# A change to a kernel

A Trainium2 kernel in raw Bass for eight cores. Each change is traced through the code before it is run; then its result is given, and at the end why.

## The inputs

From the reference program:

~~~python
kernel_name = 'mk_flamingo_gated_d1_seqx_r8_4e82dc'
~~~

The reference program's inputs, by name, type and shape, before any split over the cores:

~~~text
x: float32 [128, 64, 128]
ctx_1024: float32 [128, 64, 128]
mask_BxS2_bf1: bool [128, 64]
g_xattn: float32 [1]
g_ffn: float32 [1]
L0_xattn_gm: float32 [128]
L0_xattn_bm: float32 [128]
L0_xattn_gl: float32 [128]
L0_xattn_bl: float32 [128]
L0_xattn_Wq: float32 [128, 1024]
L0_xattn_Wk: float32 [128, 1024]
L0_xattn_Wv: float32 [128, 1024]
L0_xattn_Wo: float32 [1024, 128]
L0_ffn_U1: float32 [128, 32]
L0_ffn_V1: float32 [32, 512]
L0_ffn_b1: float32 [512]
L0_ffn_U2: float32 [512, 32]
L0_ffn_V2: float32 [32, 128]
L0_ffn_b2: float32 [128]
~~~

## The kernel

This version passes the check below. Parts that the changes do not touch are left out, as marked.

~~~python
from contextlib import ExitStack
import numpy as np
import concourse.bass as bass
from concourse import mybir
F32 = mybir.dt.float32
F32R = mybir.dt.float32r
BF16 = mybir.dt.bfloat16
U8 = mybir.dt.uint8
ALU = mybir.AluOpType
ACT = mybir.ActivationFunctionType
AX_X = mybir.AxisListType.X
NCORES = 8
P = 128
EPS = 1e-5
MASKED = 3.0e38
WARMING = 15
KEPT_WARM = 2
THIRDS = 3
FIRST = 1
GM, BM, GL, BL, G_XATTN, G_FFN, B1 = 0, 1, 2, 3, 4, 5, 6
GAMMA, BETA, B2 = 0, 1, 2
def flamingo_gated_block(
    nc: bass.Bass,
    kv_in: bass.AP,
    x_in: bass.AP,
    mask: bass.AP,
    wqkT: bass.AP,
    wvT: bass.AP,
    wo: bass.AP,
    cols: bass.AP,
    rows: bass.AP,
    u1: bass.AP,
    v1: bass.AP,
    u2: bass.AP,
    v2: bass.AP,
    out: bass.AP,
):
    NG, _, GB, D = kv_in.shape
    NB = NG * GB
    F = mask.shape[0] // NB
    Q = P - F
    KV = F + Q
    NC = 2 * wqkT.shape[3]
    H = 2 * NC
    DH = P // 2
    R3, DFF = v1.shape
    FC, RANK = u2.shape[1:]
    GT = GB * Q
    TG = GT // P
    HB = NC // 2
    W2 = H * Q // 2
    SCALE = float(DH) ** -0.5
    N_COLS, N_ROWS = cols.shape[1], rows.shape[1]
    assert D == P and Q == DH and W2 == 512 and 2 * GT == 512 and FC == 4 and NG == 4 and TG == 2
    assert R3 == THIRDS * RANK and FC * RANK == P
    def wait(eng, sem, count):
        if count > 0:
            eng.wait_ge(sem, count)
    with ExitStack() as stack:
        def sb(name, shape, dt=F32):
            return stack.enter_context(nc.sbuf_tensor(name, shape, dt))
        def sem(name):
            return stack.enter_context(nc.semaphore(name))
        w_qk = sb("w_qk", [P, 2, NC, D])
        w_vo = sb("w_vo", [P, 2, NC, D])
        raw = sb("raw", [P, NB, D])
        x1 = sb("x1", [P, NB // 2, D])
        kv = sb("kv", [P, 2, GB, D])
        kv_hi = sb("kv_hi", [P, 2, GB, D], F32R)
        kv_lo = sb("kv_lo", [P, 2, GB, D], F32R)
        kvT = sb("kvT", [P, 2, GB, KV])
        latT_hi = sb("latT_hi", [P, 2, GB, Q], F32R)
        latT_lo = sb("latT_lo", [P, 2, GB, Q], F32R)
        a_hi = sb("a_hi", [P, H, D], F32R)
        a_lo = sb("a_lo", [P, H, D], F32R)
        b_hi = sb("b_hi", [P, H, D], F32R)
# ... lines 77 to 93 left out
        b2_gated = sb("b2_gated", [P, D])
        mask_u8 = sb("mask_u8", [P, NB, F], U8)
        mask_add = sb("mask_add", [P, NB, F])
        tanh_g = sb("tanh_g", [P, 2])
        gelu_table = sb("gelu_table", [P, 1])
        var_mul = sb("var_mul", [P, 1])
        var_add = sb("var_add", [P, 1])
        kv_st = sb("kv_st", [P, 2, GB, 6])
        kv_mv = sb("kv_mv", [P, 2, GB, 2])
        kv_w = sb("kv_w", [P, 2, GB])
        kv_r = sb("kv_r", [P, 2, GB])
        x1_st = sb("x1_st", [P, 2, TG, 6])
        x1_mv = sb("x1_mv", [P, 2, TG, 2])
# ... lines 107 to 116 left out
        pt_first = x1[:, :, :].rearrange("p t d -> p (t d)")
        fin = raw[:, 0:NB // 2, :]
        ones = tT[:, 1, 0, 0:4, :].rearrange("p h q -> p (h q)").bitcast(BF16)
        xT_hi = a_lo[:, 0:2 * TG, :].rearrange("p (e t) d -> p e (t d)", e=2)
        xT_lo = a_lo[:, 2 * TG:4 * TG, :].rearrange("p (e t) d -> p e (t d)", e=2)
        r_stack = a_lo[0:R3, 4 * TG:6 * TG, :].rearrange("p (e t) d -> p e (t d)", e=2)
        b_sum = (raw[:, NB // 2:NB // 2 + 4, :], raw[:, NB // 2 + 4:NB // 2 + 8, :], kv[:, 1, :, :], kvT[:, 0, :, :])
        u_last = tT[:, 0, :, :, :].rearrange("p b h q -> p (b h q)").rearrange("p (h b q) -> p h b q", h=H, b=GB)
        s_sb = kv[:, 0, :, :].rearrange("p (e t) d -> p e (t d)", e=2)
        r_mid, r_end = slice(RANK, 2 * RANK), slice(2 * RANK, R3)
        def of_unit(tile, n):
            return tile[:, 4 * n:4 * (n + 1), :]
        def tiles_of(i):
            first = TG * i if i < NG - 1 else TG * (NG - 1) + i - (NG - 1)
            return range(first, first + (TG if i < NG - 1 else 1))
        def in_pair(i):
            first = tiles_of(i)[0] % TG
            return min(i, NG - 1) % 2, slice(first, first + len(tiles_of(i)))
        def by_head(bank):
            return bank[:, :].rearrange("p (c d) -> p c d", d=D)
        bank = [stack.enter_context(nc.psum_tensor(f"bank{n}", [P, 512], F32)) for n in range(8)]
        sc_bank, tr_bank, u_bank, t_bank, y_bank = bank[0:2], bank[2:4], bank[4:6], bank[6], bank[7]
        FOLD_A = bank[0:4]
        T0_BANKS = [bank[n] for n in (4, 5, 6, 7)]
        T0_ON_ACT = (0, 2, 4, 5, 6)
        KVT_BANKS = [t_bank, tr_bank[0], y_bank, t_bank]
        FOLD_B = [bank[n] for n in (4, 5, 7, 5)]
        XT_BANKS = [t_bank, t_bank, t_bank, y_bank, y_bank]
        YN_BANKS = [t_bank, t_bank, y_bank]
        Y_LAST = bank[0:2]
        H_BANKS = [(bank[n], bank[n + 1]) for n in (2, 2, 2, 0)]
        s_bank = bank[4]
        O_BANKS = [bank[n] for n in (5, 5, 5, 5, 6)]
        raw_in = [sem(f"raw_in{n}") for n in range(3)]
        wqk_in = [sem(f"wqk_in{n}") for n in range(2)]
        wvo_in = sem("wvo_in")
        cols_in = sem("cols_in")
        rows_in = sem("rows_in")
        mask_in = sem("mask_in")
        ffn_w_in = sem("ffn_w_in")
        x_in_done = sem("x_in_done")
        ones_done = sem("ones_done")
        ident_zero = sem("ident_zero")
        ident_done = sem("ident_done")
        var_consts = sem("var_consts")
        gates_done = sem("gates_done")
        b2_done = sem("b2_done")
        mask_done = sem("mask_done")
        ln_stats = sem("ln_stats")
        ln_mean_var = sem("ln_mean_var")
        ln_var = sem("ln_var")
        ln_rstd = sem("ln_rstd")
        z_done = sem("z_done")
        kv_scaled = sem("kv_scaled")
        kv_done = sem("kv_done")
        kv_hi_done = sem("kv_hi_done")
        kv_lo_done = sem("kv_lo_done")
        kvT_done = sem("kvT_done")
        kvT_out = sem("kvT_out")
        latT_hi_done = sem("latT_hi_done")
        latT_lo_done = sem("latT_lo_done")
        fold_a = sem("fold_a")
        a_hi_done = sem("a_hi_done")
        a_lo_done = sem("a_lo_done")
        fold_b = sem("fold_b")
        b_hi_done = sem("b_hi_done")
        b_lo_done = sem("b_lo_done")
        t0_done = sem("t0_done")
        t0_out_act = sem("t0_out_act")
        t0_out_dve = sem("t0_out_dve")
        t_done = sem("t_done")
        t_out = sem("t_out")
        scores_done = sem("scores_done")
        masked = sem("masked")
        max_done = sem("max_done")
        exp_done = sem("exp_done")
        rsum_done = sem("rsum_done")
        probs_done = sem("probs_done")
        pT_done = sem("pT_done")
        pT_hi_done = sem("pT_hi_done")
        pT_lo_done = sem("pT_lo_done")
        u_done = sem("u_done")
        u_hi_done = sem("u_hi_done")
        u_lo_done = sem("u_lo_done")
        y_done = sem("y_done")
        yT_out = sem("yT_out")
        y_nat = sem("y_nat")
        b_sum_done = sem("b_sum_done")
        y_last_done = sem("y_last_done")
        x1_done = sem("x1_done")
        x1_stats = sem("x1_stats")
        x1_mean_var = sem("x1_mean_var")
        x1_var = sem("x1_var")
        x1_rstd = sem("x1_rstd")
        half_done = sem("half_done")
        xhat_done = sem("xhat_done")
        x1_b2_done = sem("x1_b2_done")
        xT_done = sem("xT_done")
        xT_hi_done = sem("xT_hi_done")
        xT_lo_done = sem("xT_lo_done")
        ffn_hi_done = sem("ffn_hi_done")
        ffn_lo_done = sem("ffn_lo_done")
        r_done = sem("r_done")
        r_hi_done = sem("r_hi_done")
        r_lo_done = sem("r_lo_done")
        h_done = sem("h_done")
        s_done = sem("s_done")
        s_out = sem("s_out")
        gelu_done = sem("gelu_done")
        o_done = sem("o_done")
        fin_done = sem("fin_done")
        stored = sem("stored")
        RAW_OF = (0, 1, 2, 2)
        block = stack.enter_context(nc.Block())
        @block.sync
        def _(sp):
            sp.dma_start(raw[:, 0:GB, :], kv_in[0]).then_inc(raw_in[0], 16)
            sp.dma_start(col[:, :], cols).then_inc(cols_in, 16)
            sp.dma_start(w_qk[:, :, NC // 2:NC, :], wqkT[1]).then_inc(wqk_in[1], 16)
            sp.dma_start(raw[:, GB:2 * GB, :], kv_in[1]).then_inc(raw_in[1], 16)
            for i, w in enumerate((wvT, wo)):
                sp.dma_start(w_vo[:, i, :, :], w).then_inc(wvo_in, 16)
            sp.dma_start(raw[:, 2 * GB:NB, :].rearrange("p (g b) d -> p g b d", b=GB),
                         kv_in[2:NG].rearrange("g p b d -> p g b d")).then_inc(raw_in[2], 16)
            sp.wait_ge(fold_a, 4)
            for dst, src in ((u1_sb[:, :], u1), (v1_sb, v1), (u2_sb[:, :, :], u2), (v2_sb[:, :], v2)):
                sp.dma_start(dst, src).then_inc(ffn_w_in, 16)
            sp.wait_ge(u_done, 2 * FIRST)
            sp.dma_start(x1[:, :, :], x_in).then_inc(x_in_done, 16)
            for i in range(NG + 1):
                tiles = slice(tiles_of(i)[0], tiles_of(i)[-1] + 1)
                sp.wait_ge(fin_done, i + 1)
                sp.dma_start(out[:, tiles, :], fin[:, tiles, :]).then_inc(stored, 16)
            sp.wait_ge(stored, 16 * (NG + 1))
        @block.tensor
        def _(pe):
            def split3(dst, w_hi, w_lo, m_hi, m_lo, first=True, last=True):
                pe.matmul(dst, w_hi, m_hi, start=first, stop=False)
                pe.matmul(dst, w_hi, m_lo, start=False, stop=False)
                return pe.matmul(dst, w_lo, m_hi, start=False, stop=last)
            def fold(dst, n, j, left, right):
                c, rows_of = 4 * (n // 2) + j, slice(DH * (n % 2), DH * (n % 2 + 1))
                return pe.matmul(dst[:, j * P:(j + 1) * P], left[rows_of, c, :], right[rows_of, c, :],
                                 start=True, stop=True)
            def kv_transposes(g):
                pe.wait_ge(z_done, g + 1)
                if g == 0:
                    pe.wait_ge(ident_done, 1)
                if g == 1:
                    pe.wait_ge(a_lo_done, 3)
                elif g == 2:
                    pe.wait_ge(b_lo_done, 4)
                elif g == 3:
                    pe.wait_ge(t_out, NC * (g - 1))
                for b in range(GB):
                    mm = pe.transpose(KVT_BANKS[g][:, b * P:(b + 1) * P], raw[:, GB * g + b, :], ident[:, :])
                mm.then_inc(kvT_done, 1)
            def t_pair(dst, g, p):
                for n in range(2):
                    h = 2 * p + n
                    mm = split3(dst[:, n * GT:(n + 1) * GT], a_hi[:, h, :], a_lo[:, h, :],
                                latT_hi[:, g % 2, :, :].rearrange("p b q -> p (b q)"),
                                latT_lo[:, g % 2, :, :].rearrange("p b q -> p (b q)"))
                return mm
            def t_first(p):
                if p == 0:
                    pe.wait_ge(latT_lo_done, 1)
                if p % 2 == 0:
                    pe.wait_ge(a_lo_done, p // 2 + 1)
                if p == 2:
                    pe.wait_ge(kvT_out, 2)
                elif p >= 4:
                    pe.wait_ge(t0_out_act if p % 2 == 0 else t0_out_dve, (p - 4) // 2 + 1)
                t_pair(T0_BANKS[p % 4], 0, p).then_inc(t0_done, 1)
            def scores(s, h):
                g, k = s // GB, s % GB
                if g == 0:
                    if k == 0:
                        pe.wait_ge(t0_out_act, 2 if h == 0 else len(T0_ON_ACT))
                        pe.wait_ge(t0_out_dve, 2 if h == 0 else NC - len(T0_ON_ACT))
                elif k == 0 and h == 0:
                    pe.wait_ge(t_out, NC * g)
                wait(pe, exp_done, 2 * (s - 1) + h + 1)
                for n in range(HB):
# ... lines 301 to 305 left out
            def t_beside(g, p):
                if p == 0:
# ... lines 308 to 310 left out
                    elif g == 2:
                        pe.wait_ge(t_out, NC)
                    else:
                        pe.wait_ge(kvT_out, 2 * g + 2)
                else:
                    pe.wait_ge(t_out, NC * (g - 1) + p)
                    if p == NC - 2:
                        wait(pe, x1_done, g - 2)
                t_pair(t_bank, g, p).then_inc(t_done, 1)
            def u_half(s, h):
                e, b = s // GB % 2, s % GB
                if s == 0 and h == 0:
                    pe.wait_ge(kv_done, 1)
                elif h == 0 and (s == FIRST or b == 0):
                    pe.wait_ge(kv_lo_done, s // GB + 1)
                pe.wait_ge(pT_lo_done, 2 * s + h + 1)
                if s == 0:
                    pe.wait_ge(b_lo_done, 4 if h else 1)
                wait(pe, u_lo_done if s <= NB - GB else u_hi_done, 2 * (s - 1) + h + 1)
                half = slice(h * W2, (h + 1) * W2)
                if s < FIRST:
                    mm = pe.matmul(u_bank[h][:, :], kv[:, 0, b, :], pt_first[:, half], start=True, stop=True)
                else:
                    mm = split3(u_bank[h][:, :], kv_hi[:, e, b, :], kv_lo[:, e, b, :], pt_hi[:, half], pt_lo[:, half])
                mm.then_inc(u_done, 1)
            def p_transposes(s, h):
                if s == 0 and h == 0:
                    pe.wait_ge(kvT_out, 4)
                wait(pe, pT_lo_done, 2 * (s - 1) + h + 1)
                pe.wait_ge(probs_done, 2 * s + h + 1)
                for n in range(HB):
                    mm = pe.transpose(tr_bank[h][:, n * P:(n + 1) * P], probs[:, s % 2, HB * h + n, :], ident[:, :])
                mm.then_inc(pT_done, 1)
            def y_quarter(g, c):
                if c == 0:
                    wait(pe, yT_out, g)
                    if g == 0:
                        pe.wait_ge(b_lo_done, 4)
                        pe.wait_ge(kvT_out, 6)
                pe.wait_ge(u_lo_done, 2 * GB * (g + 1) - (1 if c < 2 else 0))
                for h in range(H // 4 * c, H // 4 * (c + 1)):
                    mm = split3(y_bank[:, 0:GT], b_hi[:, h, :], b_lo[:, h, :],
# ... lines 353 to 357 left out
            def y_transposes(g):
                pe.wait_ge(yT_out, g + 1)
                if g == 0:
                    pe.wait_ge(t_out, NC * (g + 2) + 6)
                elif g == 1:
                    pe.wait_ge(xT_lo_done, 1)
                for t in range(TG):
                    mm = pe.transpose(YN_BANKS[g][:, t * P:(t + 1) * P], yT[:, t * P:(t + 1) * P], ident[:, :])
                mm.then_inc(y_nat, 1)
            def y_last(t, n):
                pe.wait_ge(u_hi_done, 2 * (NB - GB + 2 * (t + 1)) - 1 + n)
                if n == 0:
                    pe.wait_ge(exp_done, 2 * NB - 1 + t)
                    pe.wait_ge(b_sum_done, 4)
                for h in range(H // 2 * n, H // 2 * (n + 1)):
                    mm = pe.matmul(Y_LAST[t][:, 0:D],
                                   u_last[:, h, 2 * t:2 * t + 2, :].rearrange("p b q -> p (b q)"), b_sum[h // 4][:, h % 4, :],
                                   start=(h == 0), stop=(h == H - 1))
                if n == 1:
                    mm.then_inc(y_last_done, 1)
            def x_transposes(i):
                pe.wait_ge(xhat_done, i + 1)
                if i == 0:
                    pe.wait_ge(t_out, NC * (NG - 1))
                elif i < NG - 1:
                    pe.wait_ge(r_lo_done, i)
                elif i == NG:
                    pe.wait_ge(xT_lo_done, NG)
                for tile in tiles_of(i):
                    t = tile % TG
                    mm = pe.transpose(XT_BANKS[i][:, t * P:(t + 1) * P], xhat[:, tile, :], ident[:, :])
                mm.then_inc(xT_done, 1)
            def r_product(g):
                if g == 0:
                    pe.wait_ge(ffn_lo_done, 2)
                    pe.wait_ge(x1_done, 2)
                pe.wait_ge(xT_lo_done, g + 1 if g < NG - 1 else NG + 1)
                split3(XT_BANKS[g][0:R3, GT:2 * GT], u1_hi[:, :], u1_lo[:, :], xT_hi[:, g % 2, :],
                       xT_lo[:, g % 2, :]).then_inc(r_done, 1)
            def h_half(g, n):
                if n == 0:
                    pe.wait_ge(r_lo_done, g + 1)
                if g == 0:
                    pe.wait_ge(pT_lo_done, 2 * NB - 1 + n)
                elif g == 3:
                    pe.wait_ge(x1_done, NG + n)
                else:
                    pe.wait_ge(gelu_done, FC * (g - 1) + 2 * (n + 1))
                for i in range(2):
# ... lines 407 to 410 left out
            def s_product(g):
                pe.wait_ge(gelu_done, FC * (g + 1))
                if g == 0:
                    pe.wait_ge(u_hi_done, 2 * NB - 1)
                else:
                    pe.wait_ge(s_out, g)
                for c in range(FC):
                    mm = pe.matmul(s_bank[c * RANK:(c + 1) * RANK, 0:GT], u2_sb[:, c, :], gelu[:, g % 2, c, :],
                                   start=True, stop=True)
                mm.then_inc(s_done, 1)
            def ffn_out(i):
                pe.wait_ge(s_out, i + 1)
                if i == 0:
                    pe.wait_ge(u_hi_done, 2 * NB)
                elif i < NG:
                    pe.wait_ge(fin_done, i)
                for tile in tiles_of(i):
                    t = tile % TG
                    mm = pe.matmul(O_BANKS[i][:, t * P:(t + 1) * P], s_sb[:, in_pair(i)[0], t * P:(t + 1) * P],
                                   v2_sb[:, :], start=True, stop=True)
                mm.then_inc(o_done, 1)
            def b_fold(m):
                if m == 0:
                    pe.wait_ge(wvo_in, 32)
                    pe.wait_ge(t0_out_act, 4)
                else:
                    pe.wait_ge(b_lo_done, 2)
                    pe.wait_ge(t0_out_dve, NC - len(T0_ON_ACT))
                for j in range(4):
                    for n in (2 * m, 2 * m + 1):
                        mm = fold(FOLD_B[n], n, j, w_vo[:, 0, :, :], w_vo[:, 1, :, :])
                        if j == 3:
                            mm.then_inc(fold_b, 1)
            def a_fold(m):
                pe.wait_ge(wqk_in[m], 16)
                for j in range(4):
                    for n in (2 * m, 2 * m + 1):
                        mm = fold(FOLD_A[n], n, j, w_qk[:, 0, :, :], w_qk[:, 1, :, :])
                        if j == 3:
                            mm.then_inc(fold_a, 1)
            def keep_warm(n):
                for _ in range(n):
                    pe.matmul(y_bank[:, :], ones[:, 0:P], ones[:, :], start=True, stop=True)
# ... lines 454 to 638 left out
        def _(act):
            def kvT_rows(g):
                return KVT_BANKS[g][:, :].rearrange("p (b f) -> p b f", b=GB)
            def latents(g):
                e = g % 2
                wait(act, scores_done, 2 * GB * (g - 1))
                if g == 0:
                    act.wait_ge(cols_in, 16)
                act.wait_ge(kvT_done, g + 1)
                act.activation(latT_hi[:, e, :, :], kvT_rows(g)[:, :, F:KV], ACT.Identity, scale=col[:, GL:GL + 1],
                               bias=col[:, BL:BL + 1]).then_inc(latT_hi_done, 1)
                act.activation(kvT[:, e, :, F:KV], kvT_rows(g)[:, :, F:KV], ACT.Identity, scale=col[:, GL:GL + 1],
                               bias=col[:, BL:BL + 1]).then_inc(kvT_out, 1)
            def context(g):
                act.activation(kvT[:, g % 2, :, 0:F], kvT_rows(g)[:, :, 0:F], ACT.Identity, scale=col[:, GM:GM + 1],
                               bias=col[:, BM:BM + 1]).then_inc(kvT_out, 1)
            def a_hi_part(n):
                act.wait_ge(fold_a, n + 1)
                act.activation(of_unit(a_hi, n), by_head(FOLD_A[n]), ACT.Copy, scale=SCALE).then_inc(a_hi_done, 1)
            def t_to_sbuf(src, e, p):
                return act.activation(tT[:, e, :, 2 * p:2 * p + 2, :].rearrange("p b h q -> p h b q"),
                                      src[:, :].rearrange("p (h b q) -> p h b q", h=2, b=GB), ACT.Copy)
            def t_first(p):
                act.wait_ge(t0_done, p + 1)
                t_to_sbuf(T0_BANKS[p % 4], 0, p).then_inc(t0_out_act, 1)
            def t_beside(g, p):
                if p == 0:
                    wait(act, scores_done, 2 * GB * (g - 1))
                act.wait_ge(t_done, NC * (g - 1) + p + 1)
                t_to_sbuf(t_bank, g % 2, p).then_inc(t_out, 1)
            def exp_half(s, h):
                e = s % 2
                act.wait_ge(max_done, 2 * s + h + 1)
                wait(act, pT_done, 2 * (s - 2) + h + 1)
                for n in range(HB):
                    c = HB * h + n
                    mm = act.activation(probs[:, e, c, :], sc_bank[h][:, n * P:(n + 1) * P], ACT.Exp,
                                        bias=neg_max[:, e, c:c + 1], accum_out=sums[:, e, c:c + 1])
                mm.then_inc(exp_done, 1)
            def pt_hi_half(s, h):
                wait(act, u_done, 2 * (s - 1) + h + 1)
                act.wait_ge(pT_done, 2 * s + h + 1)
                act.activation(pt_hi[:, h * W2:(h + 1) * W2], tr_bank[h][:, :], ACT.Copy).then_inc(pT_hi_done, 1)
            def u_hi_half(s, h):
                if s == 2 * GB and h == 0:
                    act.wait_ge(y_done, 1)
                if s == NB - GB and h == 0:
                    act.wait_ge(scores_done, 2 * (NB - GB))
                act.wait_ge(u_done, 2 * s + h + 1)
                heads = slice(H // 2 * h, H // 2 * (h + 1))
                dst = u_hi[:, s // GB % 2, heads, s % GB, :] if s < NB - GB else u_last[:, heads, s % GB, :]
                act.activation(dst, u_bank[h][:, :].rearrange("p (h q) -> p h q", q=Q), ACT.Copy).then_inc(u_hi_done, 1)
            def y_to_sbuf(g):
                act.wait_ge(y_done, g + 1)
                wait(act, y_nat, g)
                act.activation(yT[:, :], y_bank[:, 0:GT], ACT.Copy).then_inc(yT_out, 1)
            def b_hi_part(n):
                act.wait_ge(fold_b, n + 1)
                act.activation(of_unit(b_hi, n), by_head(FOLD_B[n]), ACT.Copy).then_inc(b_hi_done, 1)
            def xT_hi_part(i):
                e, t = in_pair(i)
                cols_of = slice(t.start * P, t.stop * P)
                act.wait_ge(xT_done, i + 1)
                act.activation(xT_hi[:, e, cols_of], XT_BANKS[i][:, cols_of], ACT.Copy).then_inc(xT_hi_done, 1)
            def r_hi_part(g):
                act.wait_ge(r_done, g + 1)
                act.activation(r_stack[:, g % 2, :], XT_BANKS[g][0:R3, GT:2 * GT], ACT.Copy).then_inc(r_hi_done, 1)
            def load_exp_table():
                act.wait_ge(half_done, 1)
                act.activation(gelu_table[:, :], minus_half[:, 0:1], ACT.Tanh)
            def gates():
                act.wait_ge(cols_in, 16)
                act.activation(tanh_g[:, :], col[:, G_XATTN:G_FFN + 1], ACT.Tanh).then_inc(gates_done, 1)
            def load_gelu_table():
                act.activation(gelu_table[:, :], tanh_g[:, 0:1], ACT.Gelu_apprx_tanh)
            def gelu_chunk(g, c):
                if c % 2 == 0:
                    act.wait_ge(h_done, 2 * g + c // 2 + 1)
                if c == 0:
                    wait(act, s_done, g - 1)
                act.activation(gelu[:, g % 2, c, :], H_BANKS[g][c // 2][:, (c % 2) * GT:(c % 2 + 1) * GT],
                               ACT.Gelu_apprx_tanh, bias=col[:, B1 + c:B1 + c + 1]).then_inc(gelu_done, 1)
            act.dma_start(w_qk[:, :, 0:NC // 2, :], wqkT[0]).then_inc(wqk_in[0], 16)
            act.dma_start(mask_u8[:, :, :].rearrange("p b f -> p (b f)"),
                          mask.partition_broadcast(P)).then_inc(mask_in, 16)
            act.dma_start(row[:, :, :], rows).then_inc(rows_in, 16)
            load_exp_table()
            a_hi_part(0)
            latents(0)
            context(0)
            a_hi_part(1)
            a_hi_part(2)
            a_hi_part(3)
            t_first(0)
            t_first(2)
            t_first(4)
            t_first(5)
            t_first(6)
            exp_half(0, 0)
            b_hi_part(0)
            b_hi_part(1)
            latents(1)
            context(1)
            exp_half(0, 1)
            b_hi_part(2)
            t_beside(1, 0)
            exp_half(1, 0)
            t_beside(1, 1)
            exp_half(1, 1)
            b_hi_part(3)
            t_beside(1, 2)
            exp_half(2, 0)
            t_beside(1, 3)
            exp_half(2, 1)
            t_beside(1, 4)
            u_hi_half(0, 0)
            u_hi_half(0, 1)
            pt_hi_half(1, 0)
            t_beside(1, 5)
            pt_hi_half(1, 1)
            exp_half(3, 0)
# ... lines 760 to 863 left out
            xT_hi_part(1)
            pt_hi_half(15, 0)
            u_hi_half(14, 0)
            y_to_sbuf(2)
            u_hi_half(14, 1)
            pt_hi_half(15, 1)
            u_hi_half(15, 0)
            u_hi_half(15, 1)
            r_hi_part(1)
            load_gelu_table()
            gelu_chunk(0, 0)
            gelu_chunk(0, 1)
            gelu_chunk(0, 2)
            gelu_chunk(0, 3)
            xT_hi_part(2)
            xT_hi_part(3)
            gelu_chunk(1, 0)
            gelu_chunk(1, 1)
            r_hi_part(2)
            xT_hi_part(4)
            gelu_chunk(1, 2)
            gelu_chunk(1, 3)
            r_hi_part(3)
            gelu_chunk(2, 0)
            gelu_chunk(2, 1)
            gelu_chunk(2, 2)
            gelu_chunk(2, 3)
            gelu_chunk(3, 0)
            gelu_chunk(3, 1)
            gelu_chunk(3, 2)
            gelu_chunk(3, 3)
        @block.vector
        def _(dve):
            def statistics(g):
                dve.wait_ge(raw_in[RAW_OF[g]], 16)
                for b in range(GB):
                    mm = dve.bn_stats(kv_st[:, g % 2, b, :], raw[:, GB * g + b, :])
                mm.then_inc(ln_stats, 1)
            def mean_var(g):
                dve.wait_ge(ln_stats, g + 1)
                for b in range(GB):
                    mm = dve.bn_aggr(kv_mv[:, g % 2, b, :], kv_st[:, g % 2, b, :])
                mm.then_inc(ln_mean_var, 1)
            def variance(g):
                dve.wait_ge(ln_mean_var, g + 1)
                dve.tensor_scalar(kv_w[:, g % 2, :], kv_mv[:, g % 2, :, 1], var_mul[:, 0:1], var_add[:, 0:1],
                                  ALU.mult, ALU.add).then_inc(ln_var, 1)
            def standardise(g):
                e = g % 2
                dve.wait_ge(ln_rstd, g + 1)
                for b in range(GB):
                    mm = dve.tensor_scalar(raw[:, GB * g + b, :], raw[:, GB * g + b, :], kv_mv[:, e, b, 0:1],
                                           kv_r[:, e, b:b + 1], ALU.subtract, ALU.mult)
                mm.then_inc(z_done, 1)
            def lat_lo(g):
                dve.wait_ge(kvT_out, 2 * g + 1)
                dve.tensor_tensor(latT_lo[:, g % 2, :, :], kvT[:, g % 2, :, F:KV], latT_hi[:, g % 2, :, :].bitcast(F32),
                                  ALU.subtract).then_inc(latT_lo_done, 1)
            def a_lo_part(n):
                dve.wait_ge(a_hi_done, n + 1)
                dve.scalar_tensor_tensor(of_unit(a_lo, n), by_head(FOLD_A[n]), SCALE, of_unit(a_hi, n).bitcast(F32),
                                         ALU.mult, ALU.subtract).then_inc(a_lo_done, 1)
            def b_lo_part(n):
                dve.wait_ge(b_hi_done, n + 1)
                dve.tensor_tensor(of_unit(b_lo, n), by_head(FOLD_B[n]), of_unit(b_hi, n).bitcast(F32),
                                  ALU.subtract).then_inc(b_lo_done, 1)
            def t_first(p):
                dve.wait_ge(t0_done, p + 1)
                dve.tensor_copy(tT[:, 0, :, 2 * p:2 * p + 2, :].rearrange("p b h q -> p h b q"),
                                T0_BANKS[p % 4][:, :].rearrange("p (h b q) -> p h b q", h=2, b=GB)
                                ).then_inc(t0_out_dve, 1)
            def mask_half(s, h):
                if s == 0:
                    dve.wait_ge(mask_done, 1)
                dve.wait_ge(scores_done, 2 * s + h + 1)
                v = sc_bank[h][:, :].rearrange("p (n f) -> p n f", n=HB)[:, :, 0:F]
                dve.tensor_tensor(v, v, mask_add[:, s, :].unsqueeze(1).to_broadcast([P, HB, F]),
                                  ALU.add).then_inc(masked, 1)
            def max_half(s, h):
                dve.wait_ge(masked, 2 * s + h + 1)
                dve.tensor_reduce(neg_max[:, s % 2, HB * h:HB * (h + 1)],
                                  sc_bank[h][:, :].rearrange("p (n f) -> p n f", n=HB), AX_X, ALU.max,
                                  negate=True).then_inc(max_done, 1)
            def rsum_half(s, h):
                dve.wait_ge(exp_done, 2 * s + h + 1)
                half = slice(HB * h, HB * (h + 1))
                dve.reciprocal(rsum[:, s % 2, half], sums[:, s % 2, half]).then_inc(rsum_done, 1)
            def pt_half(s, h):
                wait(dve, u_done, 2 * (s - 1) + h + 1)
                dve.wait_ge(pT_done, 2 * s + h + 1)
                dve.tensor_copy(pt_first[:, h * W2:(h + 1) * W2], tr_bank[h][:, :]).then_inc(pT_lo_done, 1)
            def pt_lo_half(s, h):
                half = slice(h * W2, (h + 1) * W2)
                dve.wait_ge(pT_hi_done, 2 * (s - FIRST) + h + 1)
                dve.tensor_tensor(pt_lo[:, half], tr_bank[h][:, :], pt_hi[:, half].bitcast(F32),
                                  ALU.subtract).then_inc(pT_lo_done, 1)
            def u_lo_half(s, h):
                e, b, heads = s // GB % 2, s % GB, slice(H // 2 * h, H // 2 * (h + 1))
                dve.wait_ge(u_hi_done, 2 * s + h + 1)
                dve.tensor_tensor(u_lo[:, e, heads, b, :], u_bank[h][:, :].rearrange("p (h q) -> p h q", q=Q),
                                  u_hi[:, e, heads, b, :].bitcast(F32), ALU.subtract).then_inc(u_lo_done, 1)
            def add_attention(i):
                tiles = slice(tiles_of(i)[0], tiles_of(i)[-1] + 1)
                if i < NG - 1:
                    dve.wait_ge(y_nat, i + 1)
                    y = YN_BANKS[i][:, 0:GT]
                else:
                    dve.wait_ge(y_last_done, i - (NG - 1) + 1)
                    y = Y_LAST[i - (NG - 1)][:, 0:D]
# ... lines 973 to 975 left out
                dve.scalar_tensor_tensor(x1[:, tiles, :], y.rearrange("p (t d) -> p t d", d=D), tanh_g[:, 0:1],
                                         x1[:, tiles, :], ALU.mult, ALU.add).then_inc(x1_done, 1)
            def x1_statistics(i):
                dve.wait_ge(x1_done, i + 1)
                for tile in tiles_of(i):
                    mm = dve.bn_stats(x1_st[:, in_pair(i)[0], tile % TG, :], x1[:, tile, :])
                mm.then_inc(x1_stats, 1)
            def x1_mean(i):
                dve.wait_ge(x1_stats, i + 1)
                for tile in tiles_of(i):
                    e = in_pair(i)[0]
                    mm = dve.bn_aggr(x1_mv[:, e, tile % TG, :], x1_st[:, e, tile % TG, :])
                mm.then_inc(x1_mean_var, 1)
            def x1_variance(i):
                e, t = in_pair(i)
                dve.wait_ge(x1_mean_var, i + 1)
                dve.tensor_scalar(x1_w[:, e, t], x1_mv[:, e, t, 1], EPS, None, ALU.add).then_inc(x1_var, 1)
            def x1_normalised(i):
                dve.wait_ge(x1_rstd, i + 1)
                for tile in tiles_of(i):
                    e, t = in_pair(i)[0], tile % TG
                    mm = dve.tensor_scalar(xhat[:, tile, :], x1[:, tile, :], x1_mv[:, e, t, 0:1],
                                           x1_r[:, e, t:t + 1], ALU.subtract, ALU.mult)
                mm.then_inc(xhat_done, 1)
            def xT_lo_part(i):
                e, t = in_pair(i)
                cols_of = slice(t.start * P, t.stop * P)
                dve.wait_ge(xT_hi_done, i + 1)
                dve.tensor_tensor(xT_lo[:, e, cols_of], XT_BANKS[i][:, cols_of], xT_hi[:, e, cols_of].bitcast(F32),
                                  ALU.subtract).then_inc(xT_lo_done, 1)
            def ffn_lo():
                dve.wait_ge(ffn_hi_done, 1)
                dve.tensor_tensor(u1_lo[:, :], u1_sb[:, :], u1_hi[:, :].bitcast(F32),
                                   ALU.subtract).then_inc(ffn_lo_done, 1)
                dve.tensor_tensor(v1_stack[r_end, :], v1_sb[r_end, :], v1_stack[r_end, :].bitcast(F32),
                                   ALU.subtract).then_inc(ffn_lo_done, 1)
            def r_lo_part(g):
                dve.wait_ge(r_hi_done, g + 1)
                dve.tensor_tensor(r_stack[r_mid, g % 2, :], XT_BANKS[g][r_mid, GT:2 * GT],
                                  r_stack[r_mid, g % 2, :].bitcast(F32), ALU.subtract).then_inc(r_lo_done, 1)
            def s_to_sbuf(i):
                e, t = in_pair(i)
                cols_of = slice(t.start * P, t.stop * P)
                dve.wait_ge(s_done, min(i, NG - 1) + 1)
                wait(dve, o_done, min(i, NG - 1) - 1)
                dve.tensor_copy(s_sb[:, e, cols_of], s_bank[:, cols_of]).then_inc(s_out, 1)
            def finish(i):
                t = in_pair(i)[1]
                tiles = slice(tiles_of(i)[0], tiles_of(i)[-1] + 1)
                dve.wait_ge(o_done, i + 1)
                dve.wait_ge(x1_b2_done, min(i, NG - 1) + 1)
                o = O_BANKS[i][:, t.start * P:t.stop * P]
                dve.scalar_tensor_tensor(fin[:, tiles, :], o.rearrange("p (t d) -> p t d", d=D), tanh_g[:, 1:2],
                                         x1_b2[:, tiles, :], ALU.mult, ALU.add).then_inc(fin_done, 1)
            dve.memset(ones[:, :], 1.0).then_inc(ones_done, 1)
            dve.memset(var_mul[0:F, :], 1.0)
# ... lines 1032 to 1238 left out
            x1_variance(2)
            x1_variance(3)
            r_lo_part(1)
            x1_normalised(2)
            x1_normalised(3)
            add_attention(4)
            x1_statistics(4)
            x1_mean(4)
            x1_variance(4)
            xT_lo_part(2)
            xT_lo_part(3)
            x1_normalised(4)
            s_to_sbuf(0)
            xT_lo_part(4)
            r_lo_part(2)
            finish(0)
            r_lo_part(3)
            s_to_sbuf(1)
            finish(1)
            s_to_sbuf(2)
            s_to_sbuf(3)
            s_to_sbuf(4)
            finish(2)
            finish(3)
            finish(4)
        @block.gpsimd
        def _(pool):
            def norm_half(s, h):
                pool.wait_ge(rsum_done, 2 * s + h + 1)
                v = probs[:, s % 2, HB * h:HB * (h + 1), :]
                pool.tensor_tensor(v, v, rsum[:, s % 2, HB * h:HB * (h + 1)].unsqueeze(2).to_broadcast([P, HB, KV]),
                                   ALU.mult).then_inc(probs_done, 1)
            def scale_rows(g):
                if g == 0:
                    pool.wait_ge(rows_in, 16)
                pool.wait_ge(z_done, g + 1)
                if g == 2:
                    pool.wait_ge(u_done, 2 * FIRST)
                if g >= 2:
                    pool.wait_ge(kv_lo_done, g - 1)
                pool.tensor_tensor(kv[:, g % 2, :, :], raw[:, GB * g:GB * (g + 1), :],
                                   row[:, GAMMA:GAMMA + 1, :].to_broadcast([P, GB, D]), ALU.mult).then_inc(kv_scaled, 1)
            def shift_rows(g):
                pool.wait_ge(kv_scaled, g + 1)
                pool.tensor_tensor(kv[:, g % 2, :, :], kv[:, g % 2, :, :],
                                   row[:, BETA:BETA + 1, :].to_broadcast([P, GB, D]), ALU.add).then_inc(kv_done, 1)
            def rows_hi(g):
                pool.wait_ge(kv_done, g + 1)
                wait(pool, u_done, 2 * GB * (g - 1))
                pool.tensor_copy(kv_hi[:, g % 2, :, :], kv[:, g % 2, :, :]).then_inc(kv_hi_done, 1)
            def rows_lo(g):
                pool.wait_ge(kv_hi_done, g + 1)
                pool.tensor_tensor(kv_lo[:, g % 2, :, :], kv[:, g % 2, :, :], kv_hi[:, g % 2, :, :].bitcast(F32),
                                   ALU.subtract).then_inc(kv_lo_done, 1)
            def x1_with_b2(g):
                tiles = slice(TG * g, TG * (g + 1))
                if g == 0:
                    pool.wait_ge(b2_done, 1)
                pool.wait_ge(x1_done, g + 1 if g < NG - 1 else NG + 1)
                pool.tensor_tensor(x1_b2[:, tiles, :], x1[:, tiles, :],
                                   b2_gated[:, :].unsqueeze(1).to_broadcast([P, TG, D]), ALU.add).then_inc(x1_b2_done, 1)
            def rstd(g):
                if g == 0:
                    pool.wait_ge(half_done, 1)
                pool.wait_ge(ln_var, g + 1)
                pool.tensor_tensor(kv_r[:, g % 2, :], kv_w[:, g % 2, :], minus_half[:, :], ALU.pow).then_inc(ln_rstd, 1)
            def mask_rows():
                pool.wait_ge(mask_in, 16)
                pool.tensor_scalar(mask_add[:, :, :].rearrange("p b f -> p (b f)"),
                                   mask_u8[:, :, :].rearrange("p b f -> p (b f)"), -1.0, MASKED, ALU.add,
                                   ALU.mult).then_inc(mask_done, 1)
            def b2_gate():
                pool.wait_ge(gates_done, 1)
                pool.wait_ge(rows_in, 16)
                pool.tensor_scalar(b2_gated[:, :], row[:, B2, :], tanh_g[:, 1:2], None, ALU.mult).then_inc(b2_done, 1)
            def ffn_hi():
                pool.wait_ge(ffn_w_in, 64)
                pool.tensor_copy(u1_hi[:, :], u1_sb[:, :])
                pool.tensor_copy(v1_stack[:, :], v1_sb).then_inc(ffn_hi_done, 1)
            def x1_scale(i):
                e, t = in_pair(i)
                pool.wait_ge(x1_var, i + 1)
                pool.tensor_tensor(x1_r[:, e, t], x1_w[:, e, t], minus_half[:, t], ALU.pow).then_inc(x1_rstd, 1)
            def b_sum_part(n):
                heads = slice(4 * n, 4 * (n + 1))
                if n == 0:
                    pool.wait_ge(kvT_done, NG)
                    pool.wait_ge(kv_scaled, NG)
                    pool.wait_ge(b_lo_done, 4)
                elif n == 2:
                    pool.wait_ge(kv_lo_done, NG)
                elif n == 3:
                    pool.wait_ge(scores_done, 2 * (NB - GB))
                pool.tensor_tensor(b_sum[n], b_hi[:, heads, :].bitcast(F32), b_lo[:, heads, :].bitcast(F32),
                                   ALU.add).then_inc(b_sum_done, 1)
            pool.memset(minus_half[:, :], -0.5).then_inc(half_done, 1)
            pool.memset(ident[:, :], 0.0).then_inc(ident_zero, 1)
            pool.wait_ge(ident_zero, 1)
            pool.affine_select(out=ident[:, :], in_=ident[:, :], compare_op=ALU.not_equal, fill=1.0, base=0,
                               pattern=[[-1, P]], channel_multiplier=1).then_inc(ident_done, 1)
            rstd(0)
            mask_rows()
            rstd(1)
            scale_rows(0)
            norm_half(0, 0)
            shift_rows(0)
            norm_half(0, 1)
            rstd(2)
            norm_half(1, 0)
            norm_half(1, 1)
            norm_half(2, 0)
            rows_hi(0)
            rows_lo(0)
            scale_rows(1)
            norm_half(2, 1)
            norm_half(3, 0)
            norm_half(3, 1)
            norm_half(4, 0)
            shift_rows(1)
            norm_half(4, 1)
            norm_half(5, 0)
            rows_hi(1)
            rows_lo(1)
            scale_rows(2)
            shift_rows(2)
            norm_half(5, 1)
            rstd(3)
            norm_half(6, 0)
            norm_half(6, 1)
            rows_hi(2)
            norm_half(7, 0)
            scale_rows(3)
            norm_half(7, 1)
            b_sum_part(0)
            b_sum_part(1)
            ffn_hi()
            norm_half(8, 0)
            norm_half(8, 1)
# ... lines 1377 to 1405 left out
            x1_scale(4)
def kernel(x, ctx_1024, mask_BxS2_bf1, g_xattn, g_ffn, L0_xattn_gm, L0_xattn_bm, L0_xattn_gl, L0_xattn_bl,
           L0_xattn_Wq, L0_xattn_Wk, L0_xattn_Wv, L0_xattn_Wo, L0_ffn_U1, L0_ffn_V1, L0_ffn_b1, L0_ffn_U2,
           L0_ffn_V2, L0_ffn_b2):
    import concourse.bacc as bacc
    from concourse.bass_utils import run_bass_kernel_spmd
    x, ctx, mask = np.asarray(x), np.asarray(ctx_1024), np.asarray(mask_BxS2_bf1)
    B, Q, D = x.shape
    F = ctx.shape[1]
    NB = B // NCORES
    def by_pair_of_heads(w):
        return np.ascontiguousarray(np.asarray(w).reshape(-1, 2, 4, P // 2, D).transpose(1, 3, 0, 2, 4).reshape(P, -1, D))
    def in_halves(*ws):
        return np.ascontiguousarray(np.stack([by_pair_of_heads(w).reshape(P, 2, -1, D) for w in ws]).transpose(2, 1, 0, 3, 4))
    def down(v, n=P):
        return np.broadcast_to(np.asarray(v).reshape(1, -1), (n, np.asarray(v).size))
    cols = np.concatenate([np.asarray(v).reshape(-1, P).T for v in (L0_xattn_gm, L0_xattn_bm, L0_xattn_gl, L0_xattn_bl)]
                          + [down(g_xattn), down(g_ffn), np.asarray(L0_ffn_b1).reshape(-1, P).T], axis=1)
    rows = np.stack([np.concatenate([down(L0_xattn_gm, F), down(L0_xattn_gl, Q)]),
                     np.concatenate([down(L0_xattn_bm, F), down(L0_xattn_bl, Q)]), down(L0_ffn_b2)], axis=1)
    u1, u2 = np.asarray(L0_ffn_U1), np.asarray(L0_ffn_U2)
    shared = {
        "wqkT": in_halves(np.asarray(L0_xattn_Wq).T, np.asarray(L0_xattn_Wk).T),
        "wvT": by_pair_of_heads(np.asarray(L0_xattn_Wv).T), "wo": by_pair_of_heads(L0_xattn_Wo),
        "cols": np.ascontiguousarray(cols), "rows": np.ascontiguousarray(rows),
        "u1": np.tile(u1, (1, THIRDS)), "v1": np.tile(np.asarray(L0_ffn_V1), (THIRDS, 1)),
        "u2": np.ascontiguousarray(u2.reshape(-1, P, u2.shape[1]).transpose(1, 0, 2)),
        "v2": np.tile(np.asarray(L0_ffn_V2), (u2.shape[0] // P, 1)),
    }
    maps = []
    for c in range(NCORES):
        mine = slice(NB * c, NB * (c + 1))
        keys = np.concatenate([ctx[mine], x[mine]], axis=1)
        maps.append({
            "kv_in": np.ascontiguousarray(keys.reshape(-1, 4, P, D).transpose(0, 2, 1, 3)),
            "x_in": np.ascontiguousarray(x[mine].reshape(NB // 2, 2 * Q, D).transpose(1, 0, 2)),
            "mask": np.ascontiguousarray(mask[mine]).view(np.uint8).reshape(-1),
        } | shared)
    nc = bacc.Bacc("TRN2", target_bir_lowering=False)
    names = ["kv_in", "x_in", "mask", "wqkT", "wvT", "wo", "cols", "rows", "u1", "v1", "u2", "v2"]
    args = [nc.dram_tensor(n, maps[0][n].shape, mybir.dt.from_np(maps[0][n].dtype), kind="ExternalInput").ap()
            for n in names]
    out = nc.dram_tensor("out", maps[0]["x_in"].shape, F32, kind="ExternalOutput").ap()
    flamingo_gated_block(nc, *args, out)
    r = run_bass_kernel_spmd(nc, maps, core_ids=list(range(NCORES)))
    return np.concatenate([r.results[c]["out"].transpose(1, 0, 2).reshape(NB, Q, D) for c in range(NCORES)], axis=0)
~~~

## The check

Each version is built for the chip and then run in the instruction-level simulator with its race detector on. The run must end, and the outputs must be finite and agree with the reference within bounds. A version can fail by a data race, a semaphore race, a deadlock, NaN or inf, wrong values, a read of memory that it has not written, or a refusal by the build. The simulator fills memory that was never written with NaN and refuses most reads of bytes that still belong to an earlier tile.

## Change 1, to the kernel above

~~~diff
--- before.py
+++ after.py
@@ -37,7 +37,7 @@
 ):
     NG, _, GB, D = kv_in.shape
     NB = NG * GB
-    F = mask.shape[0] // NB
+    F = mask.shape[1] // NB
     Q = P - F
     KV = F + Q
     NC = 2 * wqkT.shape[3]
@@ -167,6 +167,8 @@
         ln_var = sem("ln_var")
         ln_rstd = sem("ln_rstd")
         z_done = sem("z_done")
+        raw_late_in = sem("raw_late_in")
+        z_late_done = sem("z_late_done")
         kv_scaled = sem("kv_scaled")
         kv_done = sem("kv_done")
         kv_hi_done = sem("kv_hi_done")
@@ -230,7 +232,8 @@
         block = stack.enter_context(nc.Block())
         @block.sync
         def _(sp):
-            sp.dma_start(raw[:, 0:GB, :], kv_in[0]).then_inc(raw_in[0], 16)
+            sp.dma_start(raw[:, 0:2, :], kv_in[0][:, 0:2, :]).then_inc(raw_in[0], 16)
+            sp.dma_start(raw[:, 2:GB, :], kv_in[0][:, 2:GB, :]).then_inc(raw_late_in, 16)
             sp.dma_start(col[:, :], cols).then_inc(cols_in, 16)
             sp.dma_start(w_qk[:, :, NC // 2:NC, :], wqkT[1]).then_inc(wqk_in[1], 16)
             sp.dma_start(raw[:, GB:2 * GB, :], kv_in[1]).then_inc(raw_in[1], 16)
@@ -261,6 +264,7 @@
             def kv_transposes(g):
                 pe.wait_ge(z_done, g + 1)
                 if g == 0:
+                    pe.wait_ge(z_late_done, 1)
                     pe.wait_ge(ident_done, 1)
                 if g == 1:
                     pe.wait_ge(a_lo_done, 3)
@@ -720,7 +724,7 @@
                                ACT.Gelu_apprx_tanh, bias=col[:, B1 + c:B1 + c + 1]).then_inc(gelu_done, 1)
             act.dma_start(w_qk[:, :, 0:NC // 2, :], wqkT[0]).then_inc(wqk_in[0], 16)
             act.dma_start(mask_u8[:, :, :].rearrange("p b f -> p (b f)"),
-                          mask.partition_broadcast(P)).then_inc(mask_in, 16)
+                          mask).then_inc(mask_in, 16)
             act.dma_start(row[:, :, :], rows).then_inc(rows_in, 16)
             load_exp_table()
             a_hi_part(0)
@@ -897,6 +901,8 @@
             def statistics(g):
                 dve.wait_ge(raw_in[RAW_OF[g]], 16)
                 for b in range(GB):
+                    if g == 0 and b == 2:
+                        dve.wait_ge(raw_late_in, 16)
                     mm = dve.bn_stats(kv_st[:, g % 2, b, :], raw[:, GB * g + b, :])
                 mm.then_inc(ln_stats, 1)
             def mean_var(g):
@@ -911,7 +917,7 @@
             def standardise(g):
                 e = g % 2
                 dve.wait_ge(ln_rstd, g + 1)
-                for b in range(GB):
+                for b in range(2 if g == 0 else GB):
                     mm = dve.tensor_scalar(raw[:, GB * g + b, :], raw[:, GB * g + b, :], kv_mv[:, e, b, 0:1],
                                            kv_r[:, e, b:b + 1], ALU.subtract, ALU.mult)
                 mm.then_inc(z_done, 1)
@@ -1272,6 +1278,8 @@
                 if g == 0:
                     pool.wait_ge(rows_in, 16)
                 pool.wait_ge(z_done, g + 1)
+                if g == 0:
+                    pool.wait_ge(z_late_done, 1)
                 if g == 2:
                     pool.wait_ge(u_done, 2 * FIRST)
                 if g >= 2:
@@ -1302,6 +1310,12 @@
                     pool.wait_ge(half_done, 1)
                 pool.wait_ge(ln_var, g + 1)
                 pool.tensor_tensor(kv_r[:, g % 2, :], kv_w[:, g % 2, :], minus_half[:, :], ALU.pow).then_inc(ln_rstd, 1)
+            def standardise_late():
+                pool.wait_ge(ln_rstd, 1)
+                for b in (2, 3):
+                    mm = pool.tensor_scalar(raw[:, b, :], raw[:, b, :], kv_mv[:, 0, b, 0:1], kv_r[:, 0, b:b + 1],
+                                            ALU.subtract, ALU.mult)
+                mm.then_inc(z_late_done, 1)
             def mask_rows():
                 pool.wait_ge(mask_in, 16)
                 pool.tensor_scalar(mask_add[:, :, :].rearrange("p b f -> p (b f)"),
@@ -1337,6 +1351,7 @@
             pool.affine_select(out=ident[:, :], in_=ident[:, :], compare_op=ALU.not_equal, fill=1.0, base=0,
                                pattern=[[-1, P]], channel_multiplier=1).then_inc(ident_done, 1)
             rstd(0)
+            standardise_late()
             mask_rows()
             rstd(1)
             scale_rows(0)
@@ -1439,7 +1454,7 @@
         maps.append({
             "kv_in": np.ascontiguousarray(keys.reshape(-1, 4, P, D).transpose(0, 2, 1, 3)),
             "x_in": np.ascontiguousarray(x[mine].reshape(NB // 2, 2 * Q, D).transpose(1, 0, 2)),
-            "mask": np.ascontiguousarray(mask[mine]).view(np.uint8).reshape(-1),
+            "mask": np.ascontiguousarray(down(np.ascontiguousarray(mask[mine]).view(np.uint8))),
         } | shared)
     nc = bacc.Bacc("TRN2", target_bir_lowering=False)
     names = ["kv_in", "x_in", "mask", "wqkT", "wvT", "wo", "cols", "rows", "u1", "v1", "u2", "v2"]
~~~

### Trace

1. The hunks, in order.
- `F` is read from `mask.shape[1]` instead of `mask.shape[0]`.
- Two semaphores are added, `raw_late_in` and `z_late_done`.
- The group 0 load of `raw` is split: tiles 0:2 count on `raw_in[0]`, tiles 2:4 on `raw_late_in`.
- `kv_transposes(0)` on PE gains a wait on `z_late_done`.
- The mask DMA on ACT takes `mask` itself, without `partition_broadcast`.
- `statistics(0)` gains a wait before b = 2.
- `standardise(0)` on DVE covers only b = 0, 1.
- `scale_rows(0)` on Pool gains a wait on `z_late_done`.
- `standardise_late` is new on Pool: `raw` tiles 2, 3, with scalars from `kv_mv` and `kv_r`, slot 0. It is called between `rstd(0)` and `mask_rows()`.
- The host passes the mask as `down(...)`, 128 equal rows.

2. Mask shapes. `NB = NG * GB` = 16, and with `Q == DH` = 64, F must be 64. `down(v)` reshapes to (1, 1024) and broadcasts to (128, 1024); `ascontiguousarray` makes that real. So `mask.shape[1] // NB` = 1024 // 16 = 64, the old value. Had the host stayed flat, `shape[1]` would not exist, but the last hunk changes it too. The destination `mask_u8` viewed as `p (b f)` is [128, 1024] uint8, and the source is [128, 1024] uint8. No cast, so an ACT-issued DMA is allowed. `dram_tensor` takes its shape from `maps[0]`. Each partition receives the bytes the broadcast gave it.

3. The split load. `kv_in[0]` is [128, 4, 128]; its slices [:, 0:2, :] and [:, 2:4, :] match `raw[:, 0:2, :]` and `raw[:, 2:GB, :]`. The byte ranges are disjoint and each has its own semaphore, each reaching 16 once, so no wait can be filled by the other DMA. Per the Trainium skill's DMA page, two DMAs from one queue are not ordered in completion. Is each half therefore waited for on its own? `statistics(0)` waits `raw_in[0]` ≥ 16, runs `bn_stats` for b = 0, 1, then at b = 2 `dve.wait_ge(raw_late_in, 16)` precedes the read of tile 2. Tile 3 follows. For g = 1..3 the condition `g == 0 and b == 2` is false and `RAW_OF` selects 1, 2, 2 as before. `ln_stats` is incremented by b = 3, still once per group.

4. Inputs of `standardise_late`. It waits `ln_rstd` ≥ 1. The increment comes from `rstd(0)` on Pool, directly before, whose `kv_r[:, 0, :]` it reads, so the write is complete and not merely issued. That matters on Pool. For `kv_mv[:, 0, 2:4, 0]`: `rstd(0)` waited `ln_var` ≥ 1, raised by `variance(0)`, which waited `ln_mean_var` ≥ 1, raised by the last `bn_aggr`, which follows `ln_stats` ≥ 1. Hence the statistics are written, `bn_stats` has finished reading raw tiles 2, 3, and DVE has seen `raw_late_in` at 16. The in-place overwrite on Pool comes after both the load and the DVE reads.

5. Operand rules. The Pool `tensor_scalar` reads and writes SBUF float32, with two [128, 1] float32 scalars, equal dtype, no PSUM. The argument order matches the DVE form. `b2_gate` also feeds Pool a pointer scalar. In-place reads and writes stay within the same partitions, so within one core. The Trainium skill states no rule against it. The two tiles are each scaled once: DVE runs `range(2)` for g = 0, Pool `(2, 3)`.

6. Do DVE and Pool clash while both standardise? DVE touches `raw[:, 0:2]`, Pool `raw[:, 2:4]`; both only read `kv_mv` and `kv_r`, slot 0. The shared port can block one of them for a while, which is time, not error.

7. Readers of the late tiles. `kv_transposes(0)` waits `z_done` ≥ 1 and `z_late_done` ≥ 1 before the transposes of tiles 0..3. `scale_rows(0)` reads `raw[:, 0:4]` on Pool; `pool.wait_ge(z_done, g + 1)` covers DVE's half and `pool.wait_ge(z_late_done, 1)` its own, across cores as well. `z_late_done` is incremented once, by the b = 3 instruction, whose completion covers b = 2 if one core's work is in order; each core handles the same partitions in both. `fin` later overwrites `raw[:, 2:4]`, far downstream of scores that rest on these transposes.

8. Later writers of slot 0. This is the real new pair to order: `standardise(0)` used to read `kv_mv[:, 0]` on DVE, the engine of `mean_var(2)`, which writes `kv_mv[:, 0, b, :]`. The reader of b = 2, 3 is now on Pool, and `mean_var(2)` itself waits only for `ln_stats` ≥ 3. Does something on DVE order it? Any DVE wait that descends from `kvT_done` ≥ 1 does, since PE waits `z_late_done` first. `lat_lo(0)` waits `kvT_out` ≥ 1, after ACT's `latents(0)`, which waits `kvT_done` ≥ 1. `a_lo_part(1)` also waits for `a_hi_part(1)`, which ACT issues after `latents(0)` and `context(0)`; `t_first` and `mask_half(0, 0)` are later still. Only `a_lo_part(0)` lies ahead of that point. The DVE call order there is left out, so the place of `mean_var(2)` is not shown. What is printed: its data arrives in the last load of the first batch, and Pool takes `rstd(2)` after `norm_half(0, 1)`, which needs scores. Nothing printed puts it early, and nothing printed closes it outright.

9. `kv_r[:, 0]` is rewritten by `rstd(2)` on Pool. It comes after `scale_rows(0)`, which waited `z_late_done`, so the late reads are done. DVE's own reads are covered by `z_done` ≥ 1 at the same spot. `kv_w` and `kv_st` are not read by the new code.

10. Cycles. Pool: `rstd(0)` needs DVE's `variance(0)`, which needs only loads and constants; `standardise_late` needs Pool's own increment; then `mask_rows` waits for a DMA. DVE waits for neither `z_late_done` nor the mask before group 0's statistics in any printed line. `half_done` and `ident_done` are raised before the new call. PE's added wait is met by Pool without help from PE. No cycle forms. The semaphore names number below a hundred; SBUF does not grow.

11. Values. Subtract then multiply in float32 on Pool is the same arithmetic as DVE's, and a last-bit difference would not matter to the bounds.

12. Weighing. Shapes, load waits, scaling and readers all close. The riskiest new access is Pool's read of `kv_mv[:, 0, 2:4, 0:1]` against `mean_var(2)`. It is closed by `pe.wait_ge(z_late_done, 1)` through `kvT_done` and `kvT_out` into `lat_lo(0)`, provided `mean_var(2)` comes after `lat_lo(0)` or `a_lo_part(1)`. If it came earlier, a data race could be met first. The forecast is a pass.

Verdict before the run: it passes the check (chance of passing: 86 in 100).

### Result

The version passed the check. It also gave the right result on a Trainium2 chip.

## Why change 1 passed

A near version failed with a semaphore race:

~~~text
SemaphoreRace: DVE (I-1733) waits for semaphore $100 raw_in0 >= 16, which can be met by SP (I-52) (incremented it to 16) and also by SP (I-53) (incremented it to 32): on hardware the wait may pass after either.
~~~

From that version to this one:

~~~diff
--- before.py
+++ after.py
@@ -168,4 +168,5 @@
         ln_rstd = sem("ln_rstd")
         z_done = sem("z_done")
+        raw_late_in = sem("raw_late_in")
         z_late_done = sem("z_late_done")
         kv_scaled = sem("kv_scaled")
@@ -232,6 +233,6 @@
         @block.sync
         def _(sp):
-            for b in (0, 2):
-                sp.dma_start(raw[:, b:b + 2, :], kv_in[0][:, b:b + 2, :]).then_inc(raw_in[0], 16)
+            sp.dma_start(raw[:, 0:2, :], kv_in[0][:, 0:2, :]).then_inc(raw_in[0], 16)
+            sp.dma_start(raw[:, 2:GB, :], kv_in[0][:, 2:GB, :]).then_inc(raw_late_in, 16)
             sp.dma_start(col[:, :], cols).then_inc(cols_in, 16)
             sp.dma_start(w_qk[:, :, NC // 2:NC, :], wqkT[1]).then_inc(wqk_in[1], 16)
@@ -902,5 +903,5 @@
                 for b in range(GB):
                     if g == 0 and b == 2:
-                        dve.wait_ge(raw_in[0], 32)
+                        dve.wait_ge(raw_late_in, 16)
                     mm = dve.bn_stats(kv_st[:, g % 2, b, :], raw[:, GB * g + b, :])
                 mm.then_inc(ln_stats, 1)
~~~

The likeliest place to break was the split group 0 load. Two DMAs now fill `raw` tiles 0:2 and 2:4. In this version each counts on its own semaphore, once, to 16. `statistics(0)` waits `raw_in[0]` for tiles 0 and 1, and `dve.wait_ge(raw_late_in, 16)` before the `bn_stats` of tile 2.

The near version put both DMAs on `raw_in[0]`, and its first wait was still for 16. The message names SP I-53 as a second increment that can meet the wait of DVE I-1733. The DMA skill page gives the reason: a DMA's 16 arrives as separate engine increments, and two DMAs in flight on one semaphore can fill each other's count. Its cure is one semaphore per in-flight slot, which `raw_late_in` supplies.

The other new risk is Pool's in-place scaling of tiles 2 and 3. `pool.wait_ge(ln_rstd, 1)` follows all four `bn_stats` through the mean, variance and `rstd(0)`. `pe.wait_ge(z_late_done, 1)` and `pool.wait_ge(z_late_done, 1)` hold the readers. The reuse of `kv_mv` slot 0 by `mean_var(2)` depends on DVE call order that is not printed; the race detector reported nothing there.

The trace in hindsight. The forecast was right. Step 3 decided it: disjoint halves, a semaphore for each, "each reaching 16 once", and the late wait ahead of tile 2. The near version's message bears out exactly that point. Step 10's "below a hundred" recounts to 84 semaphores, and step 2's 1024 // 16 is 64.

Step 8 rests on left-out lines for one point: the place of `mean_var(2)` is not shown. Its "`t_first` and `mask_half(0, 0)` are later still" follows from printed waits: PE's `t_first(0)` waits for `latT_lo_done`, which `lat_lo(0)` raises, and `scores(0, 0)` waits for `t0_out_act`, which ACT raises only after `latents(0)`. The passing run settles that doubt for the checker. The build accepted step 5's operand form, and the chip run gave the right result.

To carry over. When one load is split into several DMAs in flight, check that no wait for a partial count shares a semaphore with a later part whose increment is ordered neither after that wait nor after the increments that the wait counts. Where part of an in-place step moves to another engine, check that each later reader of what it writes and each later writer of its operands is ordered after the moved part, as here by a wait on the new semaphore or a wait that descends from it.
